# A change to a kernel

A Trainium2 kernel in Tile for eight cores. Each change is traced through the code before it is run; then its result is given, and at the end why.

## The inputs

From the reference program:

~~~python
kernel_name = 'mk_flamingo_gated_d1_seqx_r4_51d8a4'
~~~

The reference program's inputs, by name, type and shape, before any split over the cores:

~~~text
x: bfloat16 [16, 256, 256]
ctx_1024: bfloat16 [16, 256, 256]
g_xattn: bfloat16 [1]
g_ffn: bfloat16 [1]
L0_xattn_Wq: bfloat16 [256, 256]
L0_xattn_bq: bfloat16 [256]
L0_xattn_Wk: bfloat16 [256, 256]
L0_xattn_bk: bfloat16 [256]
L0_xattn_Wv: bfloat16 [256, 256]
L0_xattn_bv: bfloat16 [256]
L0_ffn_router_kernel_DE: bfloat16 [256, 8]
L0_ffn_kernel_gating_EDF: bfloat16 [8, 256, 512]
L0_ffn_kernel_up_EDF: bfloat16 [8, 256, 512]
L0_ffn_kernel_down_EFD: bfloat16 [8, 512, 256]
~~~

## The kernel

This version passes the check below.

~~~python
import concourse.bass as bass
import concourse.tile as tile
from concourse import mybir
F32 = mybir.dt.float32
BF16 = mybir.dt.bfloat16
AF = mybir.ActivationFunctionType
OP = mybir.AluOpType
AX = mybir.AxisListType
PSUM = bass.MemoryType.PSUM
P = 128
D = 256
H = 16
HD = 16
E = 8
F = 512
C = 128
EPS = 1e-5
def input_shard_spec():
    ax = ("core_a", "core_b", "hbm")
    return {"x": (ax, None, None), "ctx_1024": (ax, None, None)}
def kernel(tc, ins, outs):
    nc = tc.nc
    x, ctx = ins["x"], ins["ctx_1024"]
    out = outs[0]
    from contextlib import ExitStack
    I32 = mybir.dt.int32
    U32 = mybir.dt.uint32
    F16 = mybir.dt.float16
    ET = mybir.EngineType
    with ExitStack() as st:
        const = st.enter_context(tc.tile_pool(name="const", bufs=1))
        wpool = st.enter_context(tc.tile_pool(name="wpool", bufs=1))
        act = st.enter_context(tc.tile_pool(name="act", bufs=1))
        work = st.enter_context(tc.tile_pool(name="work", bufs=2))
        ps_m = st.enter_context(tc.tile_pool(name="ps_m", bufs=2, space=PSUM))
        ps_x = tc.tile_pool(name="ps_x", bufs=1, space=PSUM)
        ps_xp = ps_x.__enter__()
        def ctile(pool, shape, dt, name):
            return pool.tile(shape, dt, name=name, tag=name)
        def wtile(shape, dt, name, bufs=2):
            return work.tile(shape, dt, name=name, tag=name, bufs=bufs)
        def psum_m(shape, dt):
            return ps_m.tile(shape, dt, name="pm", tag="m")
        xbank = [ps_xp.tile([P, 512], F32, name=f"xb{i}", tag=f"xb{i}") for i in range(6)]
        xt = ctile(act, [P, 2, 2, D], BF16, "xt")
        ct = ctile(act, [P, 2, 2, D], BF16, "ct")
        brow = ctile(const, [1, 2, 2, 4, 32], BF16, "brow")
        bkrow = ctile(const, [1, D], BF16, "bkrow")
        gt = ctile(const, [P, 2], BF16, "gt")
        bvb = ctile(const, [P, D], BF16, "bvb")
        wr = ctile(const, [P, 2, E], BF16, "wr")
        w_in = {n: ctile(wpool, [P, 2, D], BF16, "raw" + n) for n in ("Wk", "Wq", "Wv")}
        wqp = ctile(wpool, [P, 2, 2, 8, 32], BF16, "wqp")
        wkT = ctile(wpool, [P, 2, D], BF16, "wkT")
        wvT = ctile(wpool, [P, 2, D], BF16, "wvT")
        ident = ctile(const, [P, P], BF16, "ident")
        mhalf = ctile(const, [P, 2], F32, "mhalf")
        va = ctile(act, [P, 2, 2, H, HD + 1], BF16, "va")
        tg = ctile(const, [P, 2], F32, "tg")
        dume = ctile(const, [P, 1], F32, "dume")
        warm = ctile(const, [P, 512], BF16, "warm")
        bqk = ctile(const, [P, 6], F32, "bqk")
        cT = ctile(act, [P, 2, 4, P], BF16, "cT")
        xnT = ctile(act, [P, 2, 4, P], BF16, "xnT")
        qT = ctile(act, [P, 2, 4, 2 * P], BF16, "qT")
        kT = ctile(act, [P, 2, 2, 2 * P], BF16, "kT")
        x1 = ctile(act, [P, 2, 2, D], F32, "x1")
        mine = ctile(act, [P, 2, 2, D], BF16, "mine")
        xb = ctile(act, [P, 2, 2, D], F32, "xb")
        tbv = ctile(const, [P, D], F32, "tbv")
        identf = ctile(const, [P, P], F32, "identf")
        onesf = ctile(const, [P, P], F32, "onesf")
        tri = ctile(const, [P, P], BF16, "tri")
        ones = ctile(const, [P, P], BF16, "ones")
        iotac = ctile(const, [P, C, E], BF16, "iotac")
        iota8 = ctile(const, [P, E], F32, "iota8")
        wrc = ctile(const, [P, 2, E], F32, "wrc")
        wrf = ctile(const, [P, 2, E], F32, "wrf")
        V, A, T, G = nc.vector, nc.scalar, nc.tensor, nc.gpsimd
        MS = tc.manual_schedule(engines={ET.PE, ET.Activation, ET.DVE, ET.Pool, ET.SP})
        MS.__enter__()
        def ldw(eng, n):
            eng.dma_start(out=w_in[n][:], in_=ins["L0_xattn_" + n].rearrange("(k p) d -> p k d", p=P))
        def ldx(b):
            nc.sync.dma_start(out=xt[:, b], in_=x[b].rearrange("(p j) d -> p j d", j=2))
        def ldc(b):
            nc.sync.dma_start(out=ct[:, b], in_=ctx[b].rearrange("(p j) d -> p j d", j=2))
        V.memset(warm[:], 1.0)
        V.memset(brow[:], 0.0)
        V.memset(wqp[:], 0.0)
        V.memset(dume[:], 0.0)
        ldx(0)
        ldw(A, "Wk")
        ldc(0)
        ldw(A, "Wq")
        G.memset(ident[:], 0.0)
        G.affine_select(out=ident[:], in_=ident[:], compare_op=OP.not_equal, fill=1.0, base=0,
                        pattern=[[-1, P]], channel_multiplier=1)
        G.memset(mhalf[:], -0.5)
        G.memset(va[:, :, :, :, HD:HD + 1], 1.0)
        G.tensor_copy(out=identf[:], in_=ident[:])
        G.memset(onesf[:], 1.0 / D)
        nc.sync.dma_start(out=bkrow[:], in_=ins["L0_xattn_bk"].rearrange("(o f) -> o f", o=1))
        bqv = ins["L0_xattn_bq"].rearrange("(o a r i) -> o r a i", o=1, r=2, i=HD)
        for par in range(2):
            nc.sync.dma_start(out=brow[:, par].rearrange("o g a i -> o (g a) i")[:, :, HD * par:HD * par + HD],
                              in_=bqv[:, par])
        A.activation(dume[:], dume[:], AF.Exp)
        ldw(nc.sync, "Wv")
        nc.sync.dma_start(out=gt[:, 0:1], in_=ins["g_xattn"][:].partition_broadcast(P))
        ldx(1)
        ldc(1)
        nc.sync.dma_start(out=bvb[:], in_=ins["L0_xattn_bv"][:].partition_broadcast(P))
        nc.sync.dma_start(out=wr[:], in_=ins["L0_ffn_router_kernel_DE"].rearrange("(k p) e -> p k e", p=P))
        nc.sync.dma_start(out=gt[:, 1:2], in_=ins["g_ffn"][:].partition_broadcast(P))
        wg, wu, wd = [], [], []
        for e in range(E):
            g_ = ctile(wpool, [P, 2, F], BF16, f"wg{e}")
            u_ = ctile(wpool, [P, 2, F], BF16, f"wu{e}")
            d_ = ctile(wpool, [P, 4, D], BF16, f"wd{e}")
            nc.sync.dma_start(out=g_[:], in_=ins["L0_ffn_kernel_gating_EDF"][e].rearrange("(k p) f -> p k f", p=P))
            nc.sync.dma_start(out=u_[:], in_=ins["L0_ffn_kernel_up_EDF"][e].rearrange("(k p) f -> p k f", p=P))
            nc.sync.dma_start(out=d_[:], in_=ins["L0_ffn_kernel_down_EFD"][e].rearrange("(k p) d -> p k d", p=P))
            wg.append(g_)
            wu.append(u_)
            wd.append(d_)
        def vcopy(out, in_):
            V.tensor_copy(out=out, in_=in_)
        def acopy(out, in_):
            A.copy(out=out, in_=in_)
        def ln_stats(srcs, tagp):
            n = len(srcs)
            mv = wtile([P, n, 2], F32, "mv" + tagp)
            bs = wtile([P, n, 6], F32, "bs" + tagp)
            for i, s in enumerate(srcs):
                V.bn_stats(out=bs[:, i], in_=s)
            for i, s in enumerate(srcs):
                V.bn_aggr(out=mv[:, i, :], in_=bs[:, i])
            ve = wtile([P, n], F32, "ve" + tagp)
            V.tensor_scalar(out=ve[:], in0=mv[:, :, 1], scalar1=EPS, scalar2=None, op0=OP.add)
            rs = wtile([P, n], F32, "rs" + tagp)
            G.tensor_tensor(out=rs[:], in0=ve[:], in1=mhalf[:, 0:n], op=OP.pow)
            return mv, rs
        def ln_apply(dst, srcs, mv, rs, eng=None):
            for j, s in enumerate(srcs):
                (eng or V).tensor_scalar(out=dst[:, j], in0=s, scalar1=mv[:, j, 0:1], scalar2=rs[:, j:j + 1],
                                op0=OP.subtract, op1=OP.mult)
        def w_transposes(n, dst, ev):
            pt = psum_m([P, 2, D], BF16)
            for dk in range(2):
                for ek in range(2):
                    T.transpose(out=pt[:, dk, ek * P:(ek + 1) * P], in_=w_in[n][:, ek, dk * P:(dk + 1) * P],
                                identity=ident[:])
            if n != "Wq":
                ev(out=dst[:], in_=pt[:])
            else:
                pv = pt[:].rearrange("p k (a r i) -> p k r a i", r=2, i=HD)
                for par in range(2):
                    ev(out=dst[:, :, par, :, HD * par:HD * par + HD], in_=pv[:, :, par])
        def xpose(src, b, dst, ev):
            pt = psum_m([P, 2, 2, P], BF16)
            for j in range(2):
                for dk in range(2):
                    T.transpose(out=pt[:, dk, j], in_=src[:, j, dk * P:(dk + 1) * P], identity=ident[:])
            ev(out=dst[:, :, 2 * b:2 * b + 2], in_=pt[:])
        def wq_of(dk, g):
            return wqp[:, dk, g // 2, 4 * (g % 2):4 * (g % 2) + 4].rearrange("p a i -> p (a i)")
        def wk_of(dk, g):
            return wkT[:, dk, g * P:(g + 1) * P]
        def proj(b, dst, w_of, src, bcol, alloc, g0, ng, engs):
            pp = alloc([P, ng, 2 * P], F32)
            for gg in range(ng):
                for dk in range(2):
                    T.matmul(pp[:, gg], lhsT=w_of(dk, g0 + gg), rhs=src[:, dk, 2 * b:2 * b + 2].rearrange("p j t -> p (j t)"),
                             start=(dk == 0), stop=(dk == 1))
            for gg in range(ng):
                g = g0 + gg
                bias = bqk[:, bcol + g:bcol + g + 1]
                if engs[gg] == "v":
                    V.tensor_scalar(out=dst[:, b, g], in0=pp[:, gg], scalar1=bias, scalar2=None, op0=OP.add)
                else:
                    A.activation(dst[:, b, g], pp[:, gg], AF.Identity, bias=bias)
        def vproj(b):
            pv = psum_m([P, 2, D], F32)
            for j in range(2):
                for dk in range(2):
                    T.matmul(pv[:, j], lhsT=cT[:, dk, 2 * b + j], rhs=wvT[:, dk], start=(dk == 0), stop=(dk == 1))
            V.tensor_scalar(out=va[:, b, :, :, 0:HD], in0=pv[:].rearrange("p j (h i) -> p j h i", h=H),
                            scalar1=tg[:, 0:1], scalar2=None, op0=OP.mult)
        for i in range(5):
            T.matmul(xbank[4][:], lhsT=warm[:, 0:P], rhs=warm[:], start=True, stop=True)
        def xtile(i, bf):
            t = xbank[i]
            return lambda shape, dt: t[:].rearrange("p (g t) -> p g t", g=2)[:, 0:shape[1]]
        mv0, rs0 = ln_stats([xt[:, 0, j] for j in range(2)], "1")
        w_transposes("Wk", wkT, vcopy)
        xpose(ct[:, 0], 0, cT, acopy)
        w_transposes("Wq", wqp, acopy)
        pb = psum_m([P, 6, 2], BF16)
        for g in range(4):
            T.transpose(out=pb[:, g, 0:1], in_=brow[:, g // 2, g % 2].rearrange("o a i -> o (a i)"), identity=ident[0:1, 0:1])
        for g in range(2):
            T.transpose(out=pb[:, 4 + g, 0:1], in_=bkrow[:, g * P:(g + 1) * P], identity=ident[0:1, 0:1])
        xn0 = wtile([P, 2, D], BF16, "xn")
        ln_apply(xn0, [xt[:, 0, j] for j in range(2)], mv0, rs0)
        vcopy(out=bqk[:], in_=pb[:, :, 0])
        proj(0, kT, wk_of, cT, 4, xtile(2, 0), 0, 2, "aa")
        xpose(xn0, 0, xnT, vcopy)
        w_transposes("Wv", wvT, acopy)
        proj(0, qT, wq_of, xnT, 0, xtile(0, 0), 0, 1, "a")
        proj(0, qT, wq_of, xnT, 0, xtile(1, 0), 2, 1, "v")
        proj(0, qT, wq_of, xnT, 0, psum_m, 1, 1, "v")
        proj(0, qT, wq_of, xnT, 0, psum_m, 3, 1, "v")
        A.activation(tg[:, 0:1], gt[:, 0:1], AF.Tanh)
        ps_x.__exit__(None, None, None)
        ps_o = st.enter_context(tc.tile_pool(name="ps_o", bufs=1, space=PSUM, reuse_waits="tile"))
        ps_s = tc.tile_pool(name="ps_s", bufs=2, space=PSUM, reuse_waits="tile")
        ps_sp = ps_s.__enter__()
        def psum_s(shape, dt=F32):
            return ps_sp.tile(shape, dt, name="sc", tag="sc")
        def psum_o(shape=(P, 2, 512)):
            return ps_o.tile(list(shape), F32, name="po", tag="po")
        mv1 = {"s": ln_stats([xt[:, 1, j] for j in range(2)], "1")}
        G.memset(tri[:], 1.0)
        G.affine_select(out=tri[:], in_=tri[:], compare_op=OP.is_gt, fill=0.0, base=0,
                        pattern=[[1, P]], channel_multiplier=-1)
        G.affine_select(out=tri[:], in_=tri[:], compare_op=OP.not_equal, fill=512.0, base=0,
                        pattern=[[-1, P]], channel_multiplier=1)
        G.memset(ones[:], 1.0)
        G.iota(iotac[:], pattern=[[1, C], [0, E]], base=0, channel_multiplier=0, allow_small_or_imprecise_dtypes=True)
        G.iota(iota8[:], pattern=[[1, E]], base=0, channel_multiplier=0, allow_small_or_imprecise_dtypes=True)
        po = {}
        def scores(b, hp):
            G_, t = divmod(hp, 4)
            par, a2 = divmod(t, 2)
            sc = psum_s([P, 2, 2, 2 * P])
            for kt in range(2):
                for i in range(2):
                    r = 32 * (2 * a2 + i)
                    T.matmul(sc[:, i, kt], lhsT=kT[r:r + 32, b, G_, kt * P:(kt + 1) * P],
                             rhs=qT[r:r + 32, b, 2 * par + G_, :], start=True, stop=True)
            pr = wtile([P, 2, 2, 2 * P], BF16, "pr", 6)
            A.activation(pr[:], sc[:], AF.Exp, scale=0.25)
            return pr
        def av(b, hp, pr):
            if hp == 0:
                po[b] = psum_o()
            pov = po[b][:, :, 0:H * (HD + 1)].rearrange("p j (h i) -> p j h i", h=H)
            G_, t = divmod(hp, 4)
            par, a2 = divmod(t, 2)
            for i in range(2):
                h = 8 * G_ + 2 * (2 * a2 + i) + par
                for j in range(2):
                    for kt in range(2):
                        T.matmul(pov[:, j, h], lhsT=pr[:, i, kt, j * P:(j + 1) * P], rhs=va[:, b, kt, h],
                                 start=(kt == 0), stop=(kt == 1))
        def attn_out(b):
            pov = po[b][:, :, 0:H * (HD + 1)].rearrange("p j (h i) -> p j h i", h=H)
            rl = wtile([P, 2, H], F32, "rl")
            V.reciprocal(out=rl[:], in_=pov[:, :, :, HD])
            at = wtile([P, 2, H, HD], F32, "at")
            V.tensor_tensor(out=at[:], in0=pov[:, :, :, 0:HD],
                            in1=rl[:].unsqueeze(3).to_broadcast([P, 2, H, HD]), op=OP.mult)
            V.tensor_tensor(out=x1[:, b], in0=at[:].rearrange("p j h i -> p j (h i)"), in1=xb[:, b], op=OP.add)
        def route_steps(b, big):
            R = {}
            def s0():
                ptf = psum_m([P, 2, 2, P], F32)
                for j in range(2):
                    for dk in range(2):
                        T.transpose(out=ptf[:, dk, j], in_=x1[:, b, j, dk * P:(dk + 1) * P], identity=identf[:])
                x1T = wtile([P, 2, 2, P], F32, "x1T")
                big(out=x1T[:], in_=ptf[:])
                R["x1T"] = x1T
                R["mv"], R["rs"] = ln_stats([x1[:, b, j] for j in range(2)], "2")
            def s1():
                pl = psum_m([P, 2, E], F32)
                for j in range(2):
                    for dk in range(2):
                        T.matmul(pl[:, j], lhsT=R["x1T"][:, dk, j], rhs=wrc[:, dk], start=(dk == 0), stop=(dk == 1))
                lg = wtile([P, 2, E], F32, "lg")
                vcopy(out=lg[:], in_=pl[:])
                mx = wtile([P, 2, 8], F32, "mx")
                ix = wtile([P, 2, 8], U32, "ix")
                for j in range(2):
                    V.max(out=mx[:, j], in_=lg[:, j])
                for j in range(2):
                    V.max_index(out=ix[:, j], in_max=mx[:, j], in_values=lg[:, j])
                ixf = wtile([P, 2, 2], F32, "ixf")
                vcopy(out=ixf[:], in_=ix[:, :, 0:2])
                E12 = wtile([P, 2, 2, E], F32, "E12")
                V.tensor_tensor(out=E12[:].rearrange("p j k e -> p (j k) e"),
                                in0=iota8[:].unsqueeze(1).to_broadcast([P, 4, E]),
                                in1=ixf[:].rearrange("p j k -> p (j k)").unsqueeze(2).to_broadcast([P, 4, E]),
                                op=OP.is_equal)
                m2 = wtile([P, 2, E], BF16, "m2")
                V.tensor_tensor(out=m2[:], in0=E12[:, :, 0], in1=E12[:, :, 1], op=OP.add)
                hi = wtile([P, 2, D], BF16, "hi")
                ln_apply(hi, [x1[:, b, j] for j in range(2)], R["mv"], R["rs"], G)
                zz = wtile([P, 2, 8], F32, "zz")
                G.tensor_tensor(out=zz[:], in0=mx[:], in1=mx[:, :, 0:1].to_broadcast([P, 2, 8]), op=OP.subtract)
                G.tensor_tensor(out=zz[:], in0=zz[:], in1=R["rs"][:].unsqueeze(2).to_broadcast([P, 2, 8]), op=OP.mult)
                R.update(m2=m2, E12=E12, hi=hi, zz=zz)
            def s2():
                m2 = R["m2"]
                pp = psum_m([P, 3, E], F32)
                T.matmul(pp[:, 0], lhsT=tri[:], rhs=m2[:, 0], start=True, stop=True)
                T.matmul(pp[:, 1], lhsT=ones[:], rhs=m2[:, 0], start=True, stop=False)
                T.matmul(pp[:, 1], lhsT=tri[:], rhs=m2[:, 1], start=False, stop=True)
                for j in range(2):
                    T.matmul(pp[:, 2], lhsT=ones[:], rhs=m2[:, j], start=(j == 0), stop=(j == 1))
                pos = wtile([P, 2, E], BF16, "pos")
                V.tensor_scalar(out=pos[:], in0=pp[:, 0:2], scalar1=-512.0, scalar2=None, op0=OP.add)
                nn = wtile([1, E], I32, "nn")
                V.tensor_scalar(out=nn[:], in0=pp[0:1, 2], scalar1=1.0, scalar2=float(C), op0=OP.max, op1=OP.min)
                S = wtile([P, 2, C, E], BF16, "S")
                for j in range(2):
                    V.tensor_tensor(out=S[:, j], in0=iotac[:], in1=pos[:, j].unsqueeze(1).to_broadcast([P, C, E]),
                                    op=OP.is_equal)
                R.update(pos=pos, nn=nn, S=S)
            def s3():
                tz = wtile([P, 2, 8], F32, "tz")
                A.activation(tz[:], R["zz"][:], AF.Tanh, scale=0.5)
                dn = wtile([P, 2, 8], F32, "dn")
                V.tensor_scalar(out=dn[:], in0=tz[:], scalar1=-1.0, scalar2=1.0, op0=OP.mult, op1=OP.add)
                V.reciprocal(out=dn[:], in_=dn[:])
                es = wtile([P, 2, 8], F32, "es")
                V.scalar_tensor_tensor(out=es[:], in0=tz[:], scalar=1.0, in1=dn[:], op0=OP.add, op1=OP.mult)
                p1 = wtile([P, 2], F32, "p1")
                V.tensor_reduce(out=p1[:], in_=es[:], axis=AX.X, op=OP.add)
                V.reciprocal(out=p1[:], in_=p1[:])
                dd = wtile([P, 2], F32, "dd")
                V.scalar_tensor_tensor(out=dd[:], in0=es[:, :, 1], scalar=-1.0, in1=p1[:], op0=OP.add, op1=OP.mult)
                R["dd"] = dd
            def s4():
                th = wtile([P, 2], F32, "th")
                A.activation(th[:], R["dd"][:], AF.Tanh, scale=-0.5)
                w12 = wtile([P, 2, 2], F32, "w12")
                G.tensor_scalar(out=w12[:, :, 0], in0=th[:], scalar1=0.5, scalar2=0.5, op0=OP.mult, op1=OP.add)
                G.tensor_scalar(out=w12[:, :, 1], in0=th[:], scalar1=-0.5, scalar2=0.5, op0=OP.mult, op1=OP.add)
                wa = wtile([P, 2, 2, E], F32, "wa")
                G.tensor_tensor(out=wa[:].rearrange("p j k e -> p (j k) e"),
                                in0=R["E12"][:].rearrange("p j k e -> p (j k) e"),
                                in1=w12[:].rearrange("p j k -> p (j k)").unsqueeze(2).to_broadcast([P, 4, E]),
                                op=OP.mult)
                wt = wtile([P, 2, E], BF16, "wt")
                G.tensor_tensor(out=wt[:], in0=wa[:, :, 0], in1=wa[:, :, 1], op=OP.add)
                R["wt"] = wt
            return R, [s0, s1, s2, s3, s4]
        def gather(R, eg, evs):
            if eg == 0:
                R["xg"] = wtile([P, 2, E, C], BF16, "xg")
            for m in range(2):
                pg = psum_m([P, 4, C], F32)
                for j in range(2):
                    T.matmul(pg[:], lhsT=R["hi"][:, j, m * P:(m + 1) * P],
                             rhs=R["S"][:, j, :, 4 * eg:4 * eg + 4].rearrange("p c e -> p e c"),
                             start=(j == 0), stop=(j == 1))
                evs[m](out=R["xg"][:, m, 4 * eg:4 * eg + 4], in_=pg[:])
        def slot_weights(R):
            pw = psum_m([P, E], F32)
            for e in range(E):
                for j in range(2):
                    T.matmul(pw[:, e:e + 1], lhsT=R["S"][:, j, :, e], rhs=R["wt"][:, j, e:e + 1],
                             start=(j == 0), stop=(j == 1))
            R["wsl"] = wtile([P, E], F32, "wsl")
            vcopy(out=R["wsl"][:], in_=pw[:])
        def scat_t(R, eg, ev):
            if eg == 0:
                R["ST"] = wtile([P, E, 2, P], BF16, "ST")
            pt = psum_m([P, 4, 2, P], BF16)
            for ei in range(4):
                for j in range(2):
                    T.transpose(out=pt[:, ei, j], in_=R["S"][:, j, :, 4 * eg + ei], identity=ident[:])
            ev(out=R["ST"][:, 4 * eg:4 * eg + 4], in_=pt[:])
        def load_counts(b, R):
            _, regs = nc.values_load_multi_w_load_instructions(
                R["nn"][0:1, 0:E], engines=[ET.PE], min_val=1, max_val=C,
                skip_runtime_bounds_check_because="clamped to [1, C] where it is computed")
            sh = [T.shape_register(8 * b + e) for e in range(E)]
            for q in range(2):
                T.move_shape(sh[4 * q:4 * q + 4], [[(1, regs[4 * q + i])] for i in range(4)])
            R["sh"] = sh
        def ffn_in(R, e, dyn=True):
            pgu = fbank[e % 2]
            for gu, w in ((0, wg), (1, wu)):
                for f in range(4):
                    for dk in range(2):
                        o, r = pgu[gu][:, f], R["xg"][:, dk, e]
                        if dyn:
                            o, r = o.shape_from_register(R["sh"][e]), r.shape_from_register(R["sh"][e])
                        T.matmul(o, lhsT=w[e][:, dk, f * P:(f + 1) * P], rhs=r, start=(dk == 0), stop=(dk == 1))
            sg = wtile([P, 4, C], BF16, "sg", 3)
            A.activation(sg[:], pgu[0][:], AF.Silu)
            hT = wtile([P, 4, C], BF16, "hT", 4)
            V.tensor_tensor(out=hT[:], in0=pgu[1][:], in1=sg[:], op=OP.mult)
            return hT
        def ffn_out(R, e, hT):
            if e == 0:
                R["ys"] = wtile([P, E, D], BF16, "ys")
            py = psum_m([P, D], F32)
            for f in range(4):
                T.matmul(py[:], lhsT=hT[:, f], rhs=wd[e][:, f], start=(f == 0), stop=(f == 3))
            A.activation(R["ys"][:, e], py[:], AF.Copy, scale=R["wsl"][:, e:e + 1])
        def scatter(R, e):
            if e == 0:
                R["pf"] = psum_o()
            for j in range(2):
                T.matmul(R["pf"][:, j, 0:D], lhsT=R["ST"][:, e, j], rhs=R["ys"][:, e], start=(e == 0), stop=(e == E - 1))
        def finish(b, R):
            for j in range(2):
                V.scalar_tensor_tensor(out=mine[:, b, j], in0=R["pf"][:, j, 0:D], scalar=tg[:, 1:2], in1=x1[:, b, j],
                                       op0=OP.mult, op1=OP.add)
        def b1_xn():
            mv1["xn"] = wtile([P, 2, D], BF16, "xn")
            ln_apply(mv1["xn"], [xt[:, 1, j] for j in range(2)], *mv1["s"])
        def xb_prep():
            G.tensor_scalar(out=tbv[:], in0=bvb[:], scalar1=tg[:, 0:1], scalar2=None, op0=OP.mult)
            for b in range(2):
                for j in range(2):
                    G.tensor_tensor(out=xb[:, b, j], in0=xt[:, b, j], in1=tbv[:], op=OP.add)
            G.tensor_copy(out=wrf[:], in_=wr[:])
        def router_centre():
            pwm = psum_m([P, E], F32)
            for dk in range(2):
                T.matmul(pwm[:], lhsT=onesf[:], rhs=wrf[:, dk], start=(dk == 0), stop=(dk == 1))
            V.tensor_tensor(out=wrc[:], in0=wrf[:], in1=pwm[:].unsqueeze(1).to_broadcast([P, 2, E]), op=OP.subtract)
        R0, r0 = route_steps(0, vcopy)
        R1, r1 = route_steps(1, acopy)
        def p1(dst, w_of, src, bcol, g0, n=1):
            return lambda: proj(1, dst, w_of, src, bcol, psum_m, g0, n, "vv")
        def dummy(b, n=1):
            def f():
                for _ in range(n):
                    T.matmul(po[b][:, 0, 272:512], lhsT=warm[:, 0:P], rhs=warm[:, 0:240], start=True, stop=True)
            return f
        fill = {
            0: [lambda: vproj(0), lambda: xpose(ct[:, 1], 1, cT, vcopy), xb_prep],
            1: [b1_xn],
            2: [lambda: xpose(mv1["xn"], 1, xnT, vcopy), p1(kT, wk_of, cT, 4, 0, 2)],
            4: [p1(qT, wq_of, xnT, 0, 0), p1(qT, wq_of, xnT, 0, 2)],
            6: [p1(qT, wq_of, xnT, 0, 1), p1(qT, wq_of, xnT, 0, 3)],
            8: [router_centre, lambda: vproj(1)],
            9: [lambda: attn_out(0)],
            12: [r0[0]],
            14: [r0[1]],
            15: [r0[2]],
        }
        avs = {2: (0,), 4: (1, 2), 6: (3, 4), 8: (5, 6), 9: (7,), 12: (8, 9, 10), 14: (11, 12)}
        prs = {}
        N = 16
        prs[0] = scores(0, 0)
        for p in range(N):
            if p + 1 < N:
                prs[p + 1] = scores((p + 1) // 8, (p + 1) % 8)
            if p == N - 2:
                A.activation(dume[:], dume[:], AF.Silu)
            for q in avs.get(p, ()):
                av(q // 8, q % 8, prs.pop(q))
            for f in fill.get(p, ()):
                f()
        av(1, 5, prs.pop(13))
        av(1, 6, prs.pop(14))
        av(1, 7, prs.pop(15))
        attn_out(1)
        ps_s.__exit__(None, None, None)
        ps_f = st.enter_context(tc.tile_pool(name="ps_f", bufs=1, space=PSUM, reuse_waits="tile"))
        fbank = [[ps_f.tile([P, 4, C], F32, name=f"f{i}{k}", tag=f"f{i}{k}") for k in range(2)] for i in range(2)]
        gather(R0, 0, (acopy, vcopy))
        gather(R0, 1, (acopy, vcopy))
        r0[3]()
        r0[4]()
        load_counts(0, R0)
        A.activation(tg[:, 1:2], gt[:, 1:2], AF.Tanh)
        RR = (R0, R1)
        mfill = {
            0: [lambda: scat_t(R0, 0, vcopy)],
            1: [r1[0], lambda: slot_weights(R0), lambda: scat_t(R0, 1, acopy)],
            3: [r1[1]],
            4: [r1[2]],
            6: [lambda: gather(R1, 0, (acopy, vcopy)), r1[3]],
            7: [lambda: gather(R1, 1, (acopy, vcopy)), r1[4], lambda: load_counts(1, R1)],
            8: [lambda: slot_weights(R1), lambda: scat_t(R1, 0, vcopy)],
            9: [lambda: scat_t(R1, 1, acopy)],
        }
        sfill = {11: (), 12: (8, 9)}
        hs = {}
        for s in range(2 * E + 3):
            if s < 2 * E:
                hs[s] = ffn_in(RR[s // E], s % E, s > 1)
            for f in mfill.get(s, ()):
                f()
            if 0 <= s - 2 < 2 * E:
                ffn_out(RR[(s - 2) // E], (s - 2) % E, hs.pop(s - 2))
            for q in sfill.get(s, (s - 3,) if s >= 3 else ()):
                scatter(RR[q // E], q % E)
                if q == E - 1:
                    finish(0, R0)
        finish(1, R1)
        MS.__exit__(None, None, None)
        from concourse.libnrt import ArmIdentity
        from concourse.kernels.custom_comms.operand import get_peer_info
        pa_of = {}
        for q in range(128):
            a = ArmIdentity(q, n=128)
            pa_of[a.logical] = a.pa
        every = ctile(act, [P, 2, 8, 512], BF16, "every")
        ov = out.rearrange("(r b) (p j) d -> b p r (j d)", b=2, j=2)
        with tc.collective(replica_groups=[list(range(8))], shared_outs=[every[:]], sems=2) as cc:
            for arm in tc.SwitchCoreId(engines=[ET.Pool, ET.SP], n=128):
                rank = arm.logical % 8
                base = arm.logical - rank
                if rank:
                    info = get_peer_info(arm.pa, pa_of[base])
                    for b in range(2):
                        cc.remote_dma(every[:, b, rank], mine[:, b].rearrange("p j d -> p (j d)"),
                                      remote_sem=cc.sems[b], pid=info.peer_pid, routing_id=info.peer_routing_id,
                                      dma_engine_mask=info.peer_dma_mask)
                else:
                    cc.wait_entry_barrier(synchronizes=[])
                    for b in range(2):
                        total = sum(bin(get_peer_info(pa_of[base + r], arm.pa).peer_dma_mask).count("1")
                                    for r in range(1, 8))
                        nc.sync.dma_start(out=ov[b][:, 0], in_=mine[:, b].rearrange("p j d -> p (j d)"))
                        cc.wait_inc(cc.sems[b], total, acquire=[every[:, b, 1:8]])
                        nc.sync.dma_start(out=ov[b][:, 1:8], in_=every[:, b, 1:8])
~~~

## The check

Each version is built for the chip and then run in the instruction-level simulator with its race detector on. The run must end, and the outputs must be finite and agree with the reference within bounds. A version can fail by a data race, a semaphore race, a deadlock, NaN or inf, wrong values, a read of memory that it has not written, or a refusal by the build. The simulator fills memory that was never written with NaN and refuses most reads of bytes that still belong to an earlier tile. Tile gives a tile its slot at its first write; tiles of one tag take their slots in the order in which the code first writes them, while other ready work may be reordered; a deadlock over slots is found when the kernel is built.

## Change 1, to the kernel above

~~~diff
--- before.py
+++ after.py
@@ -76,6 +76,10 @@
         iota8 = ctile(const, [P, E], F32, "iota8")
         wrc = ctile(const, [P, 2, E], F32, "wrc")
         wrf = ctile(const, [P, 2, E], F32, "wrf")
+        den = ctile(act, [P, 2, 2, H], F32, "den")
+        okm = ctile(act, [P, 1], BF16, "okm")
+        nraw = ctile(act, [1, 2, E], F32, "nraw")
+        code = ctile(act, [1, 1], I32, "code")
         V, A, T, G = nc.vector, nc.scalar, nc.tensor, nc.gpsimd
         MS = tc.manual_schedule(engines={ET.PE, ET.Activation, ET.DVE, ET.Pool, ET.SP})
         MS.__enter__()
@@ -262,6 +266,22 @@
             V.tensor_tensor(out=at[:], in0=pov[:, :, :, 0:HD],
                             in1=rl[:].unsqueeze(3).to_broadcast([P, 2, H, HD]), op=OP.mult)
             V.tensor_tensor(out=x1[:, b], in0=at[:].rearrange("p j h i -> p j (h i)"), in1=xb[:, b], op=OP.add)
+            V.tensor_copy(out=den[:, b], in_=pov[:, :, :, HD])
+        def range_check():
+            cl = wtile([P, 4 * H], F32, "cl")
+            dv = den[:].rearrange("p b j h -> p (b j h)")
+            V.tensor_scalar(out=cl[:], in0=dv, scalar1=1e-25, scalar2=1e25, op0=OP.max, op1=OP.min)
+            V.tensor_tensor(out=cl[:], in0=cl[:], in1=dv, op=OP.is_equal)
+            V.tensor_reduce(out=okm[:], in_=cl[:], axis=AX.X, op=OP.min)
+        def flags():
+            pk = psum_m([P, 1], F32)
+            T.matmul(pk[:], lhsT=ones[:], rhs=okm[:], start=True, stop=True)
+            f2 = wtile([1, 2], F32, "f2")
+            nm = wtile([1, 1], F32, "nm")
+            V.tensor_scalar(out=f2[:, 0:1], in0=pk[0:1, :], scalar1=P - 0.5, scalar2=2.0, op0=OP.is_lt, op1=OP.mult)
+            V.tensor_reduce(out=nm[:], in_=nraw[:].rearrange("o b e -> o (b e)"), axis=AX.X, op=OP.max)
+            V.tensor_scalar(out=f2[:, 1:2], in0=nm[:], scalar1=C + 0.5, scalar2=None, op0=OP.is_gt)
+            V.tensor_tensor(out=code[:], in0=f2[:, 0:1], in1=f2[:, 1:2], op=OP.add)
         def route_steps(b, big):
             R = {}
             def s0():
@@ -312,6 +332,7 @@
                 pos = wtile([P, 2, E], BF16, "pos")
                 V.tensor_scalar(out=pos[:], in0=pp[:, 0:2], scalar1=-512.0, scalar2=None, op0=OP.add)
                 nn = wtile([1, E], I32, "nn")
+                V.tensor_copy(out=nraw[:, b], in_=pp[0:1, 2])
                 V.tensor_scalar(out=nn[:], in0=pp[0:1, 2], scalar1=1.0, scalar2=float(C), op0=OP.max, op1=OP.min)
                 S = wtile([P, 2, C, E], BF16, "S")
                 for j in range(2):
@@ -477,7 +498,9 @@
             0: [lambda: scat_t(R0, 0, vcopy)],
             1: [r1[0], lambda: slot_weights(R0), lambda: scat_t(R0, 1, acopy)],
             3: [r1[1]],
+            2: [range_check],
             4: [r1[2]],
+            5: [flags],
             6: [lambda: gather(R1, 0, (acopy, vcopy)), r1[3]],
             7: [lambda: gather(R1, 1, (acopy, vcopy)), r1[4], lambda: load_counts(1, R1)],
             8: [lambda: slot_weights(R1), lambda: scat_t(R1, 0, vcopy)],
@@ -497,7 +520,157 @@
                 if q == E - 1:
                     finish(0, R0)
         finish(1, R1)
+        codev = nc.values_load(code[0:1, 0:1], min_val=0, max_val=3,
+                               skip_runtime_bounds_check_because="a sum of 2 * (0 or 1) and 0 or 1")
         MS.__exit__(None, None, None)
+        def stage_weights(e):
+            g_, u_, d_ = wtile([P, 2, F], BF16, "sw_g"), wtile([P, 2, F], BF16, "sw_u"), wtile([P, 4, D], BF16, "sw_d")
+            one = bass.ds(e, 1)
+            nc.sync.dma_start(out=g_[:], in_=ins["L0_ffn_kernel_gating_EDF"][one].rearrange("o (k p) f -> p (o k) f", p=P))
+            nc.sync.dma_start(out=u_[:], in_=ins["L0_ffn_kernel_up_EDF"][one].rearrange("o (k p) f -> p (o k) f", p=P))
+            nc.sync.dma_start(out=d_[:], in_=ins["L0_ffn_kernel_down_EFD"][one].rearrange("o (k p) d -> p (o k) d", p=P))
+            return g_, u_, d_
+        def swiglu(ws, xin, k):
+            pgu = fbank[k]
+            for gu in range(2):
+                for f in range(4):
+                    for dk in range(2):
+                        T.matmul(pgu[gu][:, f], lhsT=ws[gu][:, dk, f * P:(f + 1) * P], rhs=xin[:, dk],
+                                 start=(dk == 0), stop=(dk == 1))
+            sg = wtile([P, 4, C], BF16, "sg", 3)
+            A.activation(sg[:], pgu[0][:], AF.Silu)
+            hT = wtile([P, 4, C], BF16, "hT", 4)
+            V.tensor_tensor(out=hT[:], in0=pgu[1][:], in1=sg[:], op=OP.mult)
+            py = psum_m([P, D], F32)
+            for f in range(4):
+                T.matmul(py[:], lhsT=hT[:, f], rhs=ws[2][:, f], start=(f == 0), stop=(f == 3))
+            return py
+        def overflow(b, R):
+            mxn = wtile([1, 8], F32, "mxn")
+            mxi = wtile([1, 8], U32, "mxi")
+            V.max(out=mxn[:], in_=nraw[:, b])
+            V.max_index(out=mxi[:], in_max=mxn[:], in_values=nraw[:, b])
+            ni = wtile([1, 8], I32, "ni")
+            V.tensor_copy(out=ni[:], in_=mxn[:])
+            ei = wtile([1, 8], I32, "ei")
+            V.tensor_copy(out=ei[:], in_=mxi[:])
+            for k in range(3):
+                n = nc.values_load(ni[0:1, k:k + 1], min_val=0, max_val=2 * P,
+                                   skip_runtime_bounds_check_because="counts of 256 tokens")
+                with tc.If(n > C):
+                    e = nc.values_load(ei[0:1, k:k + 1], min_val=0, max_val=E - 1,
+                                       skip_runtime_bounds_check_because="index of one of E values")
+                    ws = stage_weights(e)
+                    pc = wtile([P, 2], F32, "pc")
+                    wc = wtile([P, 2], BF16, "wc")
+                    V.tensor_scalar(out=pc[:], in0=R["pos"][:, :, bass.ds(e, 1)].rearrange("p j o -> p (j o)"),
+                                    scalar1=-float(C), scalar2=None, op0=OP.add)
+                    V.tensor_copy(out=wc[:], in_=R["wt"][:, :, bass.ds(e, 1)].rearrange("p j o -> p (j o)"))
+                    S2 = wtile([P, 2, C], BF16, "S2")
+                    ST2 = wtile([P, 2, P], BF16, "ST2")
+                    xg2 = wtile([P, 2, C], BF16, "xg2")
+                    for j in range(2):
+                        V.tensor_scalar(out=S2[:, j], in0=iotac[:, :, 0], scalar1=pc[:, j:j + 1], scalar2=None,
+                                        op0=OP.is_equal)
+                    pg = psum_m([P, 2, C], F32)
+                    for m in range(2):
+                        for j in range(2):
+                            T.matmul(pg[:, m], lhsT=R["hi"][:, j, m * P:(m + 1) * P], rhs=S2[:, j],
+                                     start=(j == 0), stop=(j == 1))
+                    acopy(out=xg2[:], in_=pg[:])
+                    pw = psum_m([P, 1], F32)
+                    for j in range(2):
+                        T.matmul(pw[:], lhsT=S2[:, j], rhs=wc[:, j:j + 1], start=(j == 0), stop=(j == 1))
+                    ws2 = wtile([P, 1], F32, "ws2")
+                    vcopy(out=ws2[:], in_=pw[:])
+                    pt = psum_m([P, 2, P], BF16)
+                    for j in range(2):
+                        T.transpose(out=pt[:, j], in_=S2[:, j], identity=ident[:])
+                    vcopy(out=ST2[:], in_=pt[:])
+                    py = swiglu(ws, xg2, 0)
+                    ys2 = wtile([P, D], BF16, "ys2")
+                    A.activation(ys2[:], py[:], AF.Copy, scale=ws2[:, 0:1])
+                    pa = psum_m([P, 2, D], F32)
+                    for j in range(2):
+                        T.matmul(pa[:, j], lhsT=ST2[:, j], rhs=ys2[:], start=True, stop=True)
+                    for j in range(2):
+                        V.scalar_tensor_tensor(out=mine[:, b, j], in0=pa[:, j], scalar=tg[:, 1:2], in1=mine[:, b, j],
+                                               op0=OP.mult, op1=OP.add)
+        def safe_attention():
+            qv, kv = qT[:].rearrange("p b g t -> p (b g) t"), kT[:].rearrange("p b g t -> p (b g) t")
+            vv = va[:].rearrange("p b kt h i -> p kt b h i")
+            with tc.For_i(0, 2, 1) as b:
+                with tc.For_i(0, 2, 1) as par:
+                    for G_ in range(2):
+                        qc, kc = wtile([P, 2 * P], BF16, "qc"), wtile([P, 2 * P], BF16, "kc")
+                        vcopy(out=qc[:], in_=qv[:, bass.ds(b * 4 + par * 2 + G_, 1)].rearrange("p o t -> p (o t)"))
+                        vcopy(out=kc[:], in_=kv[:, bass.ds(b * 2 + G_, 1)].rearrange("p o t -> p (o t)"))
+                        for r4 in range(4):
+                            r = 32 * r4
+                            hd = 8 * G_ + 2 * r4 + par
+                            for j in range(2):
+                                ps = psum_m([P, 2 * P], F32)
+                                T.matmul(ps[:], lhsT=qc[r:r + 32, j * P:(j + 1) * P], rhs=kc[r:r + 32, :],
+                                         start=True, stop=True)
+                                nm = wtile([P, 1], F32, "rnm")
+                                V.tensor_reduce(out=nm[:], in_=ps[:], axis=AX.X, op=OP.max)
+                                V.tensor_scalar(out=nm[:], in0=nm[:], scalar1=-0.25, scalar2=None, op0=OP.mult)
+                                ex = wtile([P, 2, P], BF16, "rex")
+                                A.activation(ex[:], ps[:].rearrange("p (k t) -> p k t", k=2), AF.Exp, scale=0.25,
+                                             bias=nm[:, 0:1])
+                                pt = psum_m([P, 2, P], BF16)
+                                for kt in range(2):
+                                    T.transpose(out=pt[:, kt], in_=ex[:, kt], identity=ident[:])
+                                pT = wtile([P, 2, P], BF16, "rpT")
+                                vcopy(out=pT[:], in_=pt[:])
+                                pv = psum_m([P, HD + 1], F32)
+                                for kt in range(2):
+                                    T.matmul(pv[:], lhsT=pT[:, kt],
+                                             rhs=vv[:, kt, bass.ds(b, 1), bass.ds(hd, 1)].rearrange("p o q i -> p (o q i)"),
+                                             start=(kt == 0), stop=(kt == 1))
+                                rl = wtile([P, 1], F32, "rrl")
+                                V.reciprocal(out=rl[:], in_=pv[:, HD:HD + 1])
+                                xo = x1[:, bass.ds(b, 1), j, bass.ds(hd * HD, HD)].rearrange("p o i -> p (o i)")
+                                xi = xb[:, bass.ds(b, 1), j, bass.ds(hd * HD, HD)].rearrange("p o i -> p (o i)")
+                                V.scalar_tensor_tensor(out=xo, in0=pv[:, 0:HD], scalar=rl[:, 0:1], in1=xi,
+                                                       op0=OP.mult, op1=OP.add)
+        def dense_experts():
+            hiT = ctile(act, [P, 2, 2, 2, P], BF16, "hiT")
+            wts = ctile(act, [P, 2, 2, E], F32, "wts")
+            acc = ctile(act, [P, 2, 2, D], F32, "acc")
+            for b in range(2):
+                R, rs_ = route_steps(b, vcopy)
+                rs_[0]()
+                rs_[1]()
+                rs_[3]()
+                rs_[4]()
+                vcopy(out=wts[:, b], in_=R["wt"][:])
+                for j in range(2):
+                    pt = psum_m([P, 2, P], BF16)
+                    for dk in range(2):
+                        T.transpose(out=pt[:, dk], in_=R["hi"][:, j, dk * P:(dk + 1) * P], identity=ident[:])
+                    vcopy(out=hiT[:, b, j], in_=pt[:])
+            V.memset(acc[:], 0.0)
+            with tc.For_i(0, E, 1) as e:
+                ws = stage_weights(e)
+                we = wtile([P, 2, 2], F32, "we")
+                vcopy(out=we[:], in_=wts[:, :, :, bass.ds(e, 1)].rearrange("p b j o -> p b (j o)"))
+                for b in range(2):
+                    for j in range(2):
+                        py = swiglu(ws, hiT[:, b, j], j)
+                        V.scalar_tensor_tensor(out=acc[:, b, j], in0=py[:], scalar=we[:, b, j:j + 1],
+                                               in1=acc[:, b, j], op0=OP.mult, op1=OP.add)
+            for b in range(2):
+                for j in range(2):
+                    V.scalar_tensor_tensor(out=mine[:, b, j], in0=acc[:, b, j], scalar=tg[:, 1:2], in1=x1[:, b, j],
+                                           op0=OP.mult, op1=OP.add)
+        with tc.If(codev > 0):
+            with tc.If(codev < 2) as cmp:
+                overflow(0, R0)
+                overflow(1, R1)
+            with cmp.Else():
+                safe_attention()
+                dense_experts()
         from concourse.libnrt import ArmIdentity
         from concourse.kernels.custom_comms.operand import get_peer_info
         pa_of = {}
~~~

### Trace

1. Hunks in the diff's order.
 - Declarations: act-pool tiles `den` (256 B per partition), `okm` (bf16), `nraw` (64 B on one partition), `code` (int32), one slot each.
 - `attn_out`: one more VectorE read of `po[b]`, into `den[:, b]`.
 - `range_check`: work tag `cl`; writes `okm`.
 - `flags`: one PSUM tile of tag `m`, work tags `f2` and `nm`; writes `code`.
 - `s2`: one more read of `pp[0:1, 2]`, into `nraw[:, b]`.
 - `mfill`: keys 2 and 5.
 - The tail: `codev` loaded inside the manual schedule, then `stage_weights`, `swiglu`, `overflow`, `safe_attention`, `dense_experts`, and nested `tc.If` blocks that may rewrite `mine` before the collective.

2. `V.tensor_copy(out=den[:, b], in_=pov[:, :, :, HD])`. Could `po[b]` be reused first? `psum_o` has one slot of two banks. For b = 0 the copy is traced at p = 9, and `av(1, 0)` takes the next tile at p = 12. For b = 1 the next taker is `scatter(R0, 0)`. The copy is a tracked accessor, so the release waits for it. Column 16 of each head was written by that head's `av` matmul, because `va[..., HD:HD + 1]` is 1.0. Heads 0 to 15 are all covered: h = 8G + 2(2a2 + i) + par. The source is PSUM, the output fp32 SBUF, and the operand shape is [P, 2, 16] on both sides.

3. `range_check` at s = 2. Are both halves of `den` written? `attn_out(0)` and `attn_out(1)` both precede the FFN loop, so yes. `cl` has 64 columns, 4 * 16, and `dv` merges b, j, h contiguously. For sane denominators the clamp changes nothing, `is_equal` gives 1.0 and the minimum is 1.0. The in-place `in0=cl` is elementwise at the same addresses, and the read-after-write between VectorE ops is tracked by dependency.

4. Does the bf16 output of `V.tensor_reduce(out=okm[:], ..., op=OP.min)` meet a low-precision check? A minimum selects one of its inputs and sums nothing; 0 and 1 are exact in bf16. The Trainium skill does not say how the builder words such a check. The printed lines show no accumulation here, though some risk for H stays.

5. `flags` at s = 5. `pk` is 128 × 1 fp32 in a tag `m` bank; `ones` and `okm` are both bf16, contraction 128. The sum is 128; `is_lt` 127.5 gives 0, times 2 is 0. `nraw[:, 0]` comes from `r0[2]` at p = 15, and `nraw[:, 1]` from `r1[2]` at s = 4, before s = 5. Both halves are therefore written before the `max` reduce. `f2[:, 0:1]` and `f2[:, 1:2]` are both written before the add. `code` receives 0 as int32 when no count passes 128. A clamped `nn` in the passing version does not by itself prove that no count exceeded 128, but 256 tokens with two choices average 64 per expert. If one did exceed it, the overflow path would run and add the missing slots.

6. Can the new `pk` tile close a cycle in the manual order? Around s = 5 the sequence is `ffn_in(5)`, `pk`, `ffn_out(3)` with `py`. `pk` needs one of tag `m`'s two slots, and the evictors of the two tiles before it were traced earlier on their engines. The matmul waits on `okm` from s = 2. The VectorE reader of `pk` waits only on that matmul. Every edge points forward in one traced order, so no cycle forms.

7. `nraw` copy in `s2`: `pp[0:1, 2]` is one partition, eight fp32 values, written by the two `ones` matmuls (j = 0 start, j = 1 stop). The column-2 group finishes before the read. The read sits between other VectorE reads of the same tile, so no other engine enters the bank.

8. `codev = nc.values_load(code[0:1, 0:1], ...)` comes after `finish(1, R1)` and inside the manual schedule. The VectorE write of `code` is far earlier and tracked. The value 0 makes `tc.If(codev > 0)` skip both inner bodies, leaving `mine` as `finish` wrote it.

9. Space. PSUM: `ps_m` 2 banks, `ps_o` 2, `ps_f` 4, total 8, and the tail takes only tag `m` and `fbank`. The largest new tag-`m` tile is `pa`, 2 × 256 × 4 = 2048 B, one bank. SBUF additions: three `sw_` tags at 2 × 2048 = 12288; S2, ST2, xg2, ys2, qc, kc, rex, rpT at 2 × 512 each = 8192; hiT 2048, acc 4096, wts 128, plus small ones, about 28.4 KB. The earlier tiles come to roughly 175 KB: experts 49152, `every` 16384, `pr` 12288, S/xg/ST/ys 32768, the rest near 65 KB. About 204 KB stands against about 212,800 B; the margin is over 5 KiB.

10. `overflow` must still build. `ds(e, 1)` slices have a unit axis, so `"p j o -> p (j o)"` keeps one step of 8. In `stage_weights`, `(o k)` has o of size 1, and the o step D*F equals 2 * 128 * F anyway. At most three experts can exceed 128 of 512 assignments, matching `range(3)`. The slot index `pos - 128` compares with iota 0 to 127. `mine` is read and written at the same elements. `pc` is an fp32 pointer scalar, and `pa` is the only PSUM tensor input of its VectorE op. Closed.

11. `safe_attention`. Index `b*4 + par*2 + G_` runs 0 to 7 and matches `qT`'s `2 * par + G_`; `b*2 + G_` runs 0 to 3. `hd = 8G + 2*r4 + par` ranges 0 to 15, agreeing with `av`. Operands start at partitions 0, 32, 64, 96 on both sides. `ps` is 1024 B. In the last op `in0=pv` is PSUM while `rl` and `xi` are SBUF. Different row tiles write different tag-`m` tiles, each reused only after eviction.

12. `dense_experts`. It calls s0, s1, s3, s4 but not s2; `R["dd"]`, `R["E12"]`, `R["zz"]`, `R["hi"]` all come from called steps, so no key is missing. The new `hi` and `wt` tiles take slots of R0 and R1, whose last readers lie in the other branch. Does that wait on a release which never runs? Tile generates the synchronisation across `If` and `Else`; its merging code is not printed, so this stays a residual builder risk. `acc` is cleared before the loop, and `wts` is filled for both b.

13. The collective. `mine` is read by `remote_dma` and by the SP copy, after the conditional blocks that may write it; Tile sees these as accessors. Nothing in `cc.sems` or in the totals is altered, so no increment meets a different wait.

14. Weighing. On the executed path only light VectorE work, one matmul and one skipped branch are added, all with their writers ahead of their readers. The riskiest new access is the read of `nraw` in `flags`, closed by `4: [r1[2]]` ahead of `5: [flags]`. Remaining risks are build-side: the bf16 minimum, and slots released across branches. A pass is forecast.

Verdict before the run: it passes the check (chance of passing: 70 in 100).

### Result

The version deadlocked.

~~~text
concourse.bass_interp.DeadlockException: Deadlock detected!
Tile hi_2291 (needed by I-2292, InstTensorScalarPtr from kernel.py::150) is waiting for a slot of tag 'hi' (without tag= or offset=, a tile's tag is its name) of pool 'work' (bufs=2); all of that tag's slots are held by hi_659, hi_946.
Tile wt_2316 (needed by I-2317, InstTensorTensor from kernel.py::368) is waiting for a slot of tag 'wt' (without tag= or offset=, a tile's tag is its name) of pool 'work' (bufs=2); all of that tag's slots are held by wt_1123, wt_753.
If the tiles on a line above must be live at the same time, raise bufs= for their tag or give some of them another tag.
Core 0, ins I-2318, InstTensorCopy from kernel.py::132 deadlocked waiting for instruction I-2317, InstTensorTensor from kernel.py::368 to complete in instruction I-2318
Core 0, ins I-2320, InstMatmult from kernel.py::651 deadlocked waiting for instruction I-2292, InstTensorScalarPtr from kernel.py::150 to complete in instruction I-2320
Core 0, ins I-2321, InstMatmult from kernel.py::651 deadlocked waiting for instruction I-2292, InstTensorScalarPtr from kernel.py::150 to complete in instruction I-2321
Core 0, ins I-2321, InstMatmult from kernel.py::651 deadlocked waiting for instruction I-2320, InstMatmult from kernel.py::651 to start in instruction I-2321
Core 0, ins I-2322, InstTensorCopy from kernel.py::132 deadlocked waiting for instruction I-2320, InstMatmult from kernel.py::651 to complete in instruction I-2322
Core 0, ins I-2322, InstTensorCopy from kernel.py::132 deadlocked waiting for instruction I-2321, InstMatmult from kernel.py::651 to complete in instruction I-2322
Core 0, ins I-2324, InstMatmult from kernel.py::651 deadlocked waiting for instruction I-2320, InstMatmult from kernel.py::651 to start in instruction I-2324
Core 0, ins I-2325, InstMatmult from kernel.py::651 deadlocke
~~~

## Trying a fix

Step 12 raised this risk but left it open. `hi_2291` and `wt_2316` are the `Else` arm's tiles; `hi_659`, `hi_946`, `wt_753` and `wt_1123` are those of `R0` and `R1`, still read by `overflow`. Both tags, at bufs=2, need slots beyond those pairs; `pos` is not rewritten there.

~~~diff
--- before.py
+++ after.py
@@ -316,5 +316,5 @@
                 m2 = wtile([P, 2, E], BF16, "m2")
                 V.tensor_tensor(out=m2[:], in0=E12[:, :, 0], in1=E12[:, :, 1], op=OP.add)
-                hi = wtile([P, 2, D], BF16, "hi")
+                hi = wtile([P, 2, D], BF16, "hi", 4)
                 ln_apply(hi, [x1[:, b, j] for j in range(2)], R["mv"], R["rs"], G)
                 zz = wtile([P, 2, 8], F32, "zz")
@@ -365,5 +365,5 @@
                                 in1=w12[:].rearrange("p j k -> p (j k)").unsqueeze(2).to_broadcast([P, 4, E]),
                                 op=OP.mult)
-                wt = wtile([P, 2, E], BF16, "wt")
+                wt = wtile([P, 2, E], BF16, "wt", 4)
                 G.tensor_tensor(out=wt[:], in0=wa[:, :, 0], in1=wa[:, :, 1], op=OP.add)
                 R["wt"] = wt
~~~

Each tag has four tiles in all: two from `R0` and `R1`, two from `dense_experts`. With four slots none waits for a release past the branches. The cost is 2 * 1024 + 2 * 32 = 2112 B per partition, on a total near 204 KB of about 212,800 B. Other tags of the called steps have no reader in `overflow`. The remaining risk is a fault in the tail loops or the collective that this deadlock hid. Chance of passing: 77 in 100.

The patched version passed the check.

The pass confirms that slots for `hi` and `wt` were what the build lacked; the patched version was not run on a chip. It cures the fault and gives up no part of the change, only 2112 B per partition. The pass shows that both arms build; if `code` is 0, as step 8 takes it, the run enters neither arm, so it does not test the values that they would write. Neither hunk was tested alone, nor were three slots per tag, which may be enough. Tags of their own for the tiles of `dense_experts` would be another place to mend.

## Why change 1 failed

The deciding rule comes from the language's terms: a tile's release depends on all its accessors, and a conditional block is scheduled as one unit. The message shows the result: the `hi` and `wt` tiles of `R0` and `R1`, made before the conditional and read in `overflow`, still hold every slot when the other arm asks for new ones. The other tags that both need, such as `E12` and `zz`, have no reader in `overflow`, and the message names none of them. Before change 1 the same `wtile` lines served only R0 and R1, two tiles for two slots.

On a chip. The build stops while the instructions are being ordered, so no program exists and nothing reaches a chip.

The trace in hindsight. Step 12 stood at the fault and let it go. It noted that the new tiles "take slots of R0 and R1, whose last readers lie in the other branch" and then left a "residual builder risk", counting on synchronisation across the branches. The count was not made: `wtile(shape, dt, name, bufs=2)`, two live tiles from R0 and R1, and two more asked for by `for b in range(2)` in `dense_experts`.

Step 8 is right that `code` = 0 skips both inner bodies, but step 14 then weighed the executed path first and called the read of `nraw` the riskiest new access, which is false: slots are allotted when the kernel is built, whichever arm would run. Step 9 added up bytes and did not count live tiles per tag. The bf16 minimum of step 4 remains in the patched version and was not refused.

To carry over. When a change adds a conditional whose one arm reads tiles made before it and whose other arm makes new tiles of the same tags, count the slots of each such tag as if the old tiles were held through the whole conditional, even if the arm never runs.
